# Expert weight loads on the sync queue: split into smaller DMAs, moved later in the attention loop, with the matching waits

A Trainium2 kernel in raw Bass, reviewed for correctness before it was run.

## The reference

~~~python
import numpy as np
import jax
import jax.numpy as jnp
def _softmax(x, axis=-1):
    return jax.nn.softmax(x, axis=axis)
def _gelu(x):
    return jax.nn.gelu(x, approximate=True)
def _silu(x):
    return jax.nn.silu(x)
def _sigmoid(x):
    return jax.nn.sigmoid(x)
def _layernorm(x, axis=-1, eps=1e-05):
    m = jnp.mean(x, axis=axis, keepdims=True)
    v = jnp.var(x, axis=axis, keepdims=True)
    return (x - m) / jnp.sqrt(v + eps)
def _scatter_add(tgt, idx, src, axis=0):
    return tgt.at[idx].add(src)
def _segment_sum(src, seg, n):
    return jax.ops.segment_sum(src, seg, n)
kernel_name = 'mk_conv_attn_hybrid_d2_conv_nchw512_r2_e72106'
def setup_inputs(seed: int=0):
    np.random.seed(seed)
    _w = jnp.asarray
    def _rec_inputs():
        import jax
        import jax.numpy as jnp
        _gk = jax.random.key(seed)
        x = 7.22e-05 + 1 * jax.random.normal(jax.random.fold_in(_gk, 1), (4, 256, 32, 32), jnp.float32)
        return x
    x = _rec_inputs()
    def _L0_conv_setup():
        import jax, jax.numpy as jnp
        import numpy as np
        B, C, H, W = (4, 256, 32, 32)
        C8 = C // 8
        key = jax.random.key(seed)
        ks = jax.random.split(key, 8)
        s = 0.02
        return {'x': jax.random.normal(ks[0], (B, C, H, W), dtype=jnp.float32), 'wq': jax.random.normal(ks[1], (C8, C), dtype=jnp.float32) * s, 'bq': jax.random.normal(ks[2], (C8,), dtype=jnp.float32) * s, 'wk': jax.random.normal(ks[3], (C8, C), dtype=jnp.float32) * s, 'bk': jax.random.normal(ks[4], (C8,), dtype=jnp.float32) * s, 'wv': jax.random.normal(ks[5], (C, C), dtype=jnp.float32) * s, 'bv': jax.random.normal(ks[6], (C,), dtype=jnp.float32) * s, 'gamma': jax.random.normal(ks[7], (1,), dtype=jnp.float32)}
    _L0_conv_all = _L0_conv_setup()
    _L0_conv_in = {k: v for k, v in _L0_conv_all.items() if k in ('wq', 'bq', 'wk', 'bk', 'wv', 'bv', 'gamma')}
    del _L0_conv_all
    def _L1_attn_setup():
        import jax, jax.numpy as jnp
        import numpy as np
        B, N, D_IN, D_OUT = (8, 1024, 256, 256)
        MEM_SIZE = 32
        def make_memory(num_steps, memory_size_internal):
            i = jnp.arange(num_steps)[:, None]
            j = jnp.arange(num_steps)[None, :]
            diff = i - j
            band = (diff > 0) & (diff <= memory_size_internal - 1)
            return jnp.where(band, diff, 0).astype(jnp.float32)
        key = jax.random.key(seed)
        k1, k2, k3, k4 = jax.random.split(key, 4)
        limit = float(np.sqrt(6.0 / (D_IN + D_OUT)))
        return {'input_data': jax.random.normal(k1, (B, N, D_IN), dtype=jnp.float32), 'W1': jax.random.uniform(k2, (D_IN, D_OUT), minval=-limit, maxval=limit, dtype=jnp.float32), 'W2': jax.random.uniform(k3, (D_IN, D_OUT), minval=-limit, maxval=limit, dtype=jnp.float32), 'bias': jax.random.normal(k4, (D_OUT,), dtype=jnp.float32)}
    _L1_attn_all = _L1_attn_setup()
    _L1_attn_in = {k: v for k, v in _L1_attn_all.items() if k in ('W1', 'W2', 'bias')}
    del _L1_attn_all
    def _L1_ffn_setup():
        import jax, jax.numpy as jnp
        import numpy as np
        TOP_K = 2
        key = jax.random.key(seed)
        k1, k2, k3, k4 = jax.random.split(key, 4)
        B, S, d = (4, 1024, 256)
        E, H = (32, 64)
        x = jax.random.normal(k1, (B, S, d), dtype=jnp.float32)
        expert_sel = jax.random.normal(k2, (E, d), dtype=jnp.float32) / np.sqrt(d).astype(np.float32)
        keys = jax.random.normal(k3, (E, d, H), dtype=jnp.float32) / np.sqrt(d).astype(np.float32)
        values = jax.random.normal(k4, (E, H, d), dtype=jnp.float32) / np.sqrt(E * H).astype(np.float32)
        return {'x': x, 'expert_sel': expert_sel, 'keys': keys, 'values': values}
    _L1_ffn_all = _L1_ffn_setup()
    _L1_ffn_in = {k: v for k, v in _L1_ffn_all.items() if k in ('expert_sel', 'keys', 'values')}
    del _L1_ffn_all
    return {'x': x, 'L0_conv_wq': _L0_conv_in['wq'], 'L0_conv_bq': _L0_conv_in['bq'], 'L0_conv_wk': _L0_conv_in['wk'], 'L0_conv_bk': _L0_conv_in['bk'], 'L0_conv_wv': _L0_conv_in['wv'], 'L0_conv_bv': _L0_conv_in['bv'], 'L0_conv_gamma': _L0_conv_in['gamma'], 'L1_attn_W1': _L1_attn_in['W1'], 'L1_attn_W2': _L1_attn_in['W2'], 'L1_attn_bias': _L1_attn_in['bias'], 'L1_ffn_expert_sel': _L1_ffn_in['expert_sel'], 'L1_ffn_keys': _L1_ffn_in['keys'], 'L1_ffn_values': _L1_ffn_in['values']}
def reference(x, L0_conv_wq, L0_conv_bq, L0_conv_wk, L0_conv_bk, L0_conv_wv, L0_conv_bv, L0_conv_gamma, L1_attn_W1, L1_attn_W2, L1_attn_bias, L1_ffn_expert_sel, L1_ffn_keys, L1_ffn_values):
    import jax
    import jax.numpy as jnp
    def _L0_conv_ref(x, wq, bq, wk, bk, wv, bv, gamma):
        import jax, jax.numpy as jnp
        import numpy as np
        B, C, H, W = (4, 256, 32, 32)
        C8 = C // 8
        b, c, h, w = x.shape
        q = jnp.einsum('bchw,oc->bohw', x, wq) + bq[None, :, None, None]
        k = jnp.einsum('bchw,oc->bohw', x, wk) + bk[None, :, None, None]
        v = jnp.einsum('bchw,oc->bohw', x, wv) + bv[None, :, None, None]
        qf = q.reshape(b, c // 8, h * w)
        kf = k.reshape(b, c // 8, h * w)
        energy = jnp.einsum('bci,bcj->bij', qf, kf).reshape(b, h, w, h, w)
        attn = jax.nn.softmax(energy, axis=-1)
        out = jnp.einsum('bchk,bhwkv->bcwv', v, attn)
        return gamma * out + x
    def _L1_attn_ref(input_data, W1, W2, bias):
        import jax, jax.numpy as jnp
        import numpy as np
        B, N, D_IN, D_OUT = (8, 1024, 256, 256)
        MEM_SIZE = 32
        def make_memory(num_steps, memory_size_internal):
            i = jnp.arange(num_steps)[:, None]
            j = jnp.arange(num_steps)[None, :]
            diff = i - j
            band = (diff > 0) & (diff <= memory_size_internal - 1)
            return jnp.where(band, diff, 0).astype(jnp.float32)
        num_steps = input_data.shape[1]
        memory = make_memory(num_steps, MEM_SIZE + 1)
        h_hatt = jnp.einsum('nm,bmd->bnd', memory, input_data)
        h = jnp.einsum('bnd,de->bne', input_data, W1)
        h = h + jnp.einsum('bnd,de->bne', h_hatt, W2) + bias
        return h
    def _L1_ffn_ref(x, expert_sel, keys, values):
        import jax, jax.numpy as jnp
        import numpy as np
        TOP_K = 2
        B, S, d = x.shape
        E = keys.shape[0]
        xt = x.reshape(-1, d)
        T = xt.shape[0]
        sel = jax.nn.sigmoid(xt @ expert_sel.T)
        sel_val, sel_idx = jax.lax.top_k(sel, TOP_K)
        w = jnp.zeros((T, E), dtype=xt.dtype).at[jnp.arange(T)[:, None], sel_idx].add(sel_val)
        h = jax.nn.relu(jnp.einsum('td,edh->teh', xt, keys))
        out = jnp.einsum('teh,te,ehv->tv', h, w, values)
        return out.reshape(B, S, -1)
    def _gn(v, G=32, eps=1e-05):
        B_, C_, H_, W_ = v.shape
        g = v.reshape(B_, G, C_ // G, H_, W_)
        m = jnp.mean(g, axis=(2, 3, 4), keepdims=True)
        s = jnp.var(g, axis=(2, 3, 4), keepdims=True)
        return ((g - m) / jnp.sqrt(s + eps)).reshape(v.shape)
    def _ln_c(v, eps=1e-06):
        m = jnp.mean(v, axis=1, keepdims=True)
        s = jnp.var(v, axis=1, keepdims=True)
        return (v - m) / jnp.sqrt(s + eps)
    def _ln_t(v, eps=1e-05):
        m = jnp.mean(v, axis=-1, keepdims=True)
        s = jnp.var(v, axis=-1, keepdims=True)
        return (v - m) / jnp.sqrt(s + eps)
    def _to_tokens(v):
        B_, C_, H_, W_ = v.shape
        return v.reshape(B_, C_, H_ * W_).transpose(0, 2, 1)
    def _from_tokens(t, like):
        B_, C_, H_, W_ = like.shape
        return t.transpose(0, 2, 1).reshape(B_, C_, H_, W_)
    x = _L0_conv_ref(x, L0_conv_wq, L0_conv_bq, L0_conv_wk, L0_conv_bk, L0_conv_wv, L0_conv_bv, L0_conv_gamma)
    t = _to_tokens(x)
    t = t + _L1_attn_ref(_ln_t(t), L1_attn_W1, L1_attn_W2, L1_attn_bias)
    t = t + _L1_ffn_ref(_ln_t(t), L1_ffn_expert_sel, L1_ffn_keys, L1_ffn_values)
    x = _from_tokens(t, x)
    return x
_drawn_inputs = setup_inputs
def setup_inputs(seed=0):
    import zlib
    import numpy as np
    out = dict(_drawn_inputs(seed))
    spreads = {}
    factors = {'L0_conv_wq': 6.889,
     'L0_conv_bq': 8.0,
     'L0_conv_wk': 6.755,
     'L0_conv_bk': 8.0,
     'L1_attn_W1': 6.166,
     'L1_attn_bias': 6.704,
     'L1_ffn_expert_sel': 8.0,
     'L1_ffn_keys': 8.0,
     'L1_ffn_values': 8.0}
    for name, (base, spread) in spreads.items():
        noise = np.random.default_rng([zlib.crc32(name.encode()), seed]).standard_normal(out[name].shape)
        drawn = base * np.exp(spread * noise) if base else spread * noise
        out[name] = jnp.asarray(drawn.astype(out[name].dtype))
    for name, factor in factors.items():
        out[name] = (out[name] * factor).astype(out[name].dtype)
    return out
~~~

## The kernel before

This version passed the check below.

Parts that the change does not touch are left out, as marked.

~~~python
import concourse.bass as bass
from concourse import mybir
from contextlib import ExitStack
F32 = mybir.dt.float32
F32R = mybir.dt.float32r
BF16 = mybir.dt.bfloat16
I32 = mybir.dt.int32
U32 = mybir.dt.uint32
ALU = mybir.AluOpType
ACT = mybir.ActivationFunctionType
AX = mybir.AxisListType
P = 128
B, C, H, W = 4, 256, 32, 32
HW = H * W
N = B * HW
TB = HW // P
NT = N // P
CH = C // P
QK = C // 8
WT = P // H
KB = W // WT
REACH = 32
NE, HID = 32, 64
CAP = N + P
ROW = C + 4
ID, WEIGHT, MEAN = C, C + 1, C + 2
HALF = P // 2
QUARTER = P // 4
SLOT_TILES = -(-(2 * N + NE * (QUARTER - 1)) // P)
MIN_FULL = (2 * N - NE * (P - 1)) // P
GROUP = 4
NB = 4
XB = 8
EARLY = 3
BY_ACT = 8
AHEAD = 5
FIRST_BY_SP = 2
SUMS = 4
SUM_ROWS = 8
TAIL_ROWS = 6
IN_PLACE = N - TAIL_ROWS * P
BLK = 8
LN_EPS = 1e-5
PB = NE * (HALF // BLK) // P
PR = NE * BLK // P
FILL_WARM = 6
DRAIN_WARM = 3
PLAN_WARM = 8
FIRST_WARM = 9
WARM = 14
PADROW = 2 * N
S_AV, S_TURN, S_MIX, S_NORM2, S_ROUTE, S_POS, S_SEND = 1, 2, 3, 4, 5, 6, 7
LAST = S_SEND
RB = 5
END_COPY = 6
LAST_FULL = 4
Q_STEP, K_STEP = 2, 3
def attention_moe(nc, x_cm, x_key, x_tok, wqk4, bqk4, wvT, bv, gamma, w1, w2, bias, selT, keys, values, out):
    slots_d = nc.dram_tensor("slot_rows", [NE * CAP + P, ROW], F32, kind="Internal").ap()
    with ExitStack() as ctx:
        def sb(name, shape, dt=F32):
            return ctx.enter_context(nc.sbuf_tensor(name, shape, dt))
        def ps(name, shape, dt=F32):
            return ctx.enter_context(nc.psum_tensor(name, shape, dt))
        def sem(name):
            return ctx.enter_context(nc.semaphore(name))
        wqk = sb("wqk", [P, CH, 5 * QK])
        bqk = sb("bqk", [4 * QK, 2])
        wv = sb("wv", [P, CH, C])
        gbv = sb("gbv", [P, C])
        gam = sb("gam", [P, 1])
        w12_hi = sb("w12_hi", [P, CH, 2, C], F32R)
        w12_lo = sb("w12_lo", [P, CH, 2, C], F32R)
        biasb = sb("biasb", [P, C])
        sels = sb("sels", [P, CH, NE])
        keys_s = sb("keys_s", [P, CH, NE, HID])
        values_s = sb("values_s", [P, NE, C])
        ident = sb("ident", [P, P])
        band = sb("band", [P, 2 * P])
        band_r = sb("band_r", [P, 2 * P], F32R)
        upper = sb("upper", [P, P], BF16)
        ones_b = sb("ones_b", [P, P], BF16)
        ones_f = sb("ones_f", [P, 4 * NE])
        warm = sb("warm", [P, 512], BF16)
        unused = sb("unused", [P, 1])
        iota_e = sb("iota_e", [P, 2, NE])
        lbase = sb("lbase", [P, 4, NE])
        ebase = lbase[:, 0, :]
        entry = sb("entry", [P, 2])
        twice = sb("twice", [P, 1])
        out_ids = sb("out_ids", [P, NT, 2])
        pad_rows = sb("pad_rows", [P, BLK, ROW])
        half_neg = sb("half_neg", [P, 1])
        xc_or_xin = sb("xc_or_xin", [P, max(2 * CH * HW, NB * GROUP * ROW)])
        xc = xc_or_xin[:, 0:2 * CH * HW].rearrange("p (b a n) -> p b a n", b=2, a=CH)
        q_s = sb("q_s", [P, 2, TB, H])
        k_s = sb("k_s", [P, 2, WT, KB, W])
        k_once = sb("k_once", [P, KB * W])
        vT = sb("vT", [P, 2, KB, C])
        xt = sb("xt", [P, 4, C])
        prob = sb("prob", [P, 2, KB * WT, W])
# ... lines 102 to 175 left out
        QV = far - (-(XB - NB) * GROUP * ROW // C)
# ... lines 177 to 181 left out
        kk = k_s.rearrange("p b g j v -> p b (g j v)")
        kk_two = kk[:, :, 0:GROUP * CH * HID].rearrange("p b (w a n) -> p b w a n", w=GROUP // 2, a=CH)
        kk_half = kk.rearrange("p b (k a n) -> p b k a n", k=GROUP, a=CH)
        hT = q_s.rearrange("p b t h -> p (b t h)").rearrange("p (b k n) -> p b k n", b=2, k=GROUP // 2)
# ... lines 186 to 192 left out
        X = ps("X", [P, 2048])
        bank = [X[:, i * 512:(i + 1) * 512] for i in range(4)] + [ps(f"bank{i}", [P, 512])[:, :] for i in range(4, 8)]
        E = X.rearrange("p (w c) -> p w c", w=WT)[:, :, 0:KB * W]
# ... lines 196 to 209 left out
        H_half = [bank[2 + b].rearrange("p (k n) -> p k n", k=GROUP) for b in range(2)]
        Y_p = [[bank[i + side].rearrange("p (k n) -> p k n", k=GROUP // 2) for side in range(2)] for i in (6, 4)]
        ld_wqk, ld_bqk, ld_first = sem("ld_wqk"), sem("ld_bqk"), [sem(f"ld_first{c}") for c in range(2)]
        ld_wv, ld_wmix, ld_bcast, ld_keys = sem("ld_wv"), sem("ld_wmix"), sem("ld_bcast"), sem("ld_keys")
        ld_xc = [sem(f"ld_xc{i}") for i in range(2)]
        ld_xk = sem("ld_xk")
# ... lines 216 to 252 left out
        GROUPS = SLOT_TILES // GROUP
        NO_PAD_GROUPS = MIN_FULL // GROUP
        WHOLE_GROUPS = (2 * N - NE * (P - QUARTER)) // P // GROUP
        QUARTER_GROUPS = GROUPS - NE * QUARTER // P // GROUP
        def parts(n):
            return 1 if n < WHOLE_GROUPS else 2 if n < QUARTER_GROUPS else 4
        def rows_loaded(n):
            return 16 * GROUP * sum(parts(m) for m in range(n % XB, n + 1, XB))
        def row_buffer(n):
            return xin[:, n % XB] if n % XB < NB else xin_far[:, n % XB - NB]
        def tail_rows(r):
            return out[r * N + IN_PLACE:(r + 1) * N, :].rearrange("(p k) e -> p (k e)", k=TAIL_ROWS)
        def tail_half(i):
            return slice(i * TAIL_ROWS * C // 2, (i + 1) * TAIL_ROWS * C // 2)
        def sent_before(n):
            return 16 * GROUP * (n // NB)
        def all_sent(i):
            return 16 * GROUP * len(range(i, GROUPS, NB))
        def side_of(k):
            return slice((k % 2) * HID, (k % 2 + 1) * HID)
        def entries(what, n):
            if parts(n) == 4:
# ... lines 275 to 286 left out
        def quarter_keys(n, k, two):
            return pads_as_keys[:, two, k] if n == QUARTER_GROUPS else kk_half[:, two, k]
        def quarter_values(n, k, two):
            return t2[:, QV + two * GROUP + k, :] if n == QUARTER_GROUPS else vv_half[:, two, k, :]
        def proj_work(s):
            b, j = s // TB + 1, s % TB
            return (b, j) if s >= 0 and b < B else None
        def end_copied(t):
            return 0 <= t < NT - LAST_FULL and t % TB < TB - 1
        def ends_copied(t):
            return len([n for n in range(t % 2, t + 1, 2) if end_copied(n)])
        def k_made(b):
            return 2 + b
        def tile(s, lag):
            return s - lag if 0 <= s - lag < NT else None
        def tiles(s, lag):
            if lag not in (S_MIX, S_NORM2, S_ROUTE):
                return [s - lag] if 0 <= s - lag < NT else []
            if s - lag == NT - 2:
                return [NT - 2, NT - 1]
            return [s - lag] if 0 <= s - lag < NT - 2 else []
        def hz_at(t):
            return bank[1 + t % 2] if t >= NT - 2 else hz_p
        def u2T_at(t):
            return bank[3][:, 0:C].rearrange("p (a n) -> p a n", a=CH) if t == NT - 1 else t2_p
        def pos_at():
            return bank[0][:, C:C + NE]
        def h_at(t):
            return hz_at(t)[:, 0:C]
        def z_at(t):
            return hz_at(t)[:, C:2 * C]
        def xc_loads(b):
            return 16 * (b // 2 + b % 2)
        def v_no(b, j):
            return b * KB + j
        def v_at(b, j):
            return bank[4][:, C:2 * C] if (b, j) == (1, 0) else v_p
        block = ctx.enter_context(nc.Block())
        @block.sync
        def _(sp):
            half = "(a p) n -> p a n"
            sp.dma_start(wqk[:, :, :], wqk4.rearrange(half, p=P)).then_inc(ld_wqk, 16)
            for c in range(2):
                sp.dma_start(xc[:, 0, :, c * HW // 2:(c + 1) * HW // 2],
                             x_cm[:, c * HW // 2:(c + 1) * HW // 2].rearrange(half, p=P)).then_inc(ld_first[c], 16)
            sp.dma_start(bqk[:, :], bqk4).then_inc(ld_bqk, 16)
            sp.dma_start(wv[:, :, :], wvT.rearrange(half, p=P)).then_inc(ld_wv, 16)
            sp.dma_start(gbv[:, :], bv.to_broadcast([P, C])).then_inc(ld_bcast, 16)
            sp.dma_start(gam[:, :], gamma.to_broadcast([P, 1])).then_inc(ld_bcast, 16)
            sp.dma_start(biasb[:, :], bias.to_broadcast([P, C])).then_inc(ld_bcast, 16)
            sp.dma_start(xc[:, 1, :, :], x_cm[:, HW:2 * HW].rearrange(half, p=P)).then_inc(ld_xc[1], 16)
            sp.dma_start(w12[:, 0], w1.rearrange(half, p=P)).then_inc(ld_wmix, 16)
            sp.dma_start(w12[:, 1], w2.rearrange(half, p=P)).then_inc(ld_wmix, 16)
            sp.dma_start(sels[:, :, :], selT.rearrange(half, p=P)).then_inc(ld_wmix, 16)
            def load_key_tokens(b):
                after(sp, k_mm, k_made(b - 1) if b > 1 else 0)
                sp.dma_start(xk[:, :, :], x_key[:, b * HW:(b + 1) * HW].rearrange(half, p=P)).then_inc(ld_xk, 16)
            load_key_tokens(1)
            def spread_k(b):
                sp.wait_ge(k_out, k_made(b))
                after(sp, e_mm, TB * (b - 1))
                for c in range(WT):
                    for g in range(WT):
                        sp.dma_start(k_s[c * QK:(c + 1) * QK, b % 2, g].rearrange("p j v -> p (j v)"),
                                     k_once[g * QK:(g + 1) * QK, :]).then_inc(k_spread, 16)
            def copy_end(t):
                sp.wait_ge(z_lo_done, t + 1)
                after(sp, h_mm, t)
                for part, z in enumerate((z_hi, z_lo)):
                    sp.dma_start(z_end[part * REACH:(part + 1) * REACH, t % 2, :].bitcast(F32),
                                 z[P - REACH:P, t % 3, :].bitcast(F32)).then_inc(z_ended[t % 2], 16)
            for t in range(NT):
                if t == 4:
                    sp.dma_start(keys_s[:, :, :, :], keys.rearrange("(a p) e h -> p a e h", p=P)).then_inc(ld_keys, 16)
                    for side in range(2):
                        sp.dma_start(values_s[side * HID:(side + 1) * HID, :, :], values).then_inc(ld_keys, 16)
                if t >= 4:
                    sp.wait_ge(t1_done, t - 3)
                sp.dma_start(xt[:, t % 4, :], x_tok[t * P:(t + 1) * P, :]).then_inc(ld_xt[t % 4], 16)
                if end_copied(t - END_COPY):
                    copy_end(t - END_COPY)
                if t % TB == TB - 1 and t // TB + 1 < B:
                    spread_k(t // TB + 1)
                b = t // TB + 2
                if t % TB == 6 and b < B:
                    load_key_tokens(b)
                if t % TB == 4 and 2 <= b < B:
                    sp.wait_ge(v_mm, v_no(b - 2, KB - 1) + 1)
                    sp.wait_ge(q_mm, b - 1)
                    sp.wait_ge(k_mm, k_made(b - 2))
                    sp.dma_start(xc[:, b % 2, :, :],
                                 x_cm[:, b * HW:(b + 1) * HW].rearrange(half, p=P)).then_inc(ld_xc[b % 2], 16)
            for t in range(NT - END_COPY, NT):
                if end_copied(t):
                    copy_end(t)
            sp.wait_ge(const_done, 1)
            sp.dma_start(slots_d[NE * CAP:NE * CAP + P, :], pad_rows[:, 0, :]).then_inc(spare_done, 16)
            sp.wait_ge(spare_done, 16)
            sp.wait_ge(sched_out, 1)
            starts = [sp.alloc_register(f"start{k}") for k in range(4 * (GROUP - 1))]
            def load_group(n):
                if n == 0:
                    start = loaded(sp, starts[:FIRST_BY_SP], entries(1, n)[:, 0:2 * FIRST_BY_SP:2], NE * CAP)
                    for i in range(RB):
                        sp.wait_ge(scattered[i], 2 * 16 * len(range(i, NT, RB)))
                elif parts(n) == 1:
                    start = loaded(sp, starts[:GROUP], entries(1, n)[:, ::2], NE * CAP)
                else:
                    start = loaded(sp, starts[:parts(n) * (GROUP - 1)], entries(1, n)[:, 0:parts(n) * (GROUP - 1)], NE * CAP)
                if n == NB:
                    sp.wait_ge(u2_copied, NT)
                if n >= XB:
                    sp.wait_ge(cols_out, 2 * (n - XB) + 2)
                    sp.wait_ge(rebuilt, n - XB + 1)
                for k in range(FIRST_BY_SP if n == 0 else GROUP - 1 if n >= BY_ACT else GROUP):
                    if parts(n) == 1:
                        sp.dma_start(row_buffer(n)[:, k, :], slots_d[bass.ds(start[k], P), :]).then_inc(ld_rows[n % XB], 16)
                    else:
                        size = P // parts(n)
                        for r in range(parts(n)):
                            sp.dma_start(row_buffer(n)[r * size:(r + 1) * size, k, :],
                                         slots_d[bass.ds(start[parts(n) * k + r], size), :]).then_inc(ld_rows[n % XB], 16)
            for n in range(GROUPS):
                if n == NO_PAD_GROUPS:
                    sp.wait_ge(pads_done, 16 * (PB + PR))
                load_group(n)
            for i in range(NB):
# ... lines 414 to 420 left out
        def _(pool):
# ... lines 422 to 541 left out
            for r in range(2):
                g.memset(hT_half[r * HID:(r + 1) * HID, :, :, (1 - r) * HALF:(2 - r) * HALF], 0.0).then_inc(zeroed, 1)
            pool.wait_ge(padr_done, 2)
            blocks_d = slots_d.rearrange("(n k) c -> n (k c)", k=BLK)
# ... lines 546 to 577 left out
        def _(act):
# ... lines 579 to 642 left out
            for s in range(NT):
# ... lines 644 to 659 left out
                if s == 0:
                    act.wait_ge(ld_wmix, 48)
                    a.activation(w12_hi[:, :, :, :], w12_as, ACT.Copy).then_inc(w_hi_done, 1)
                    act.wait_ge(const_done, 1)
                    for side in range(2):
                        a.activation(band_end[side * REACH:(side + 1) * REACH, :], band[P - REACH:P, P:2 * P], ACT.Copy)
                    a.activation(band_r[:, :], band[:, :], ACT.Copy).then_inc(band_done, 1)
                work = proj_work(s)
# ... lines 668 to 719 left out
            second_copy(NT - 1)
            columns_written(NT - 1)
            def transposed(n):
                for q in range(2):
                    act.wait_ge(T_mm, 2 * n + q + 1)
                    if n >= 2:
                        act.wait_ge(H_mm, n - 1)
                    a.activation(uT[:, n % 2, 2 * q:2 * q + 2], T_p[q], ACT.Copy).then_inc(T_out, 1)
            def residual(n):
                after(act, y_sent[n % NB], sent_before(n))
                act.wait_ge(ld_rows[n % XB], rows_loaded(n))
                for k in range(GROUP):
                    done = a.activation(yb[:, n % NB, k, :], row_buffer(n)[:, k, 0:C], ACT.Identity,
                                        bias=row_buffer(n)[:, k, MEAN:MEAN + 1], scale=row_buffer(n)[:, k, MEAN + 1:MEAN + 2])
                done.then_inc(rebuilt, 1)
            experts = [act.alloc_register(f"keys_expert{k}") for k in range(4 * GROUP)]
            last_starts = [act.alloc_register(f"last_start{k}") for k in range(4)]
            def load_last_tile(n):
                at = entry_of(n, GROUP - 1, 0)
                start = loaded(act, last_starts[:parts(n)], entries(1, n)[:, at:at + parts(n)], NE * CAP)
                if n == BY_ACT:
                    act.wait_ge(pads_done, 16 * (PB + PR))
                act.wait_ge(cols_out, 2 * (n - XB) + 2)
                act.wait_ge(rebuilt, n - XB + 1)
                for r in range(parts(n)):
                    size = P // parts(n)
                    a.dma_start(row_buffer(n)[r * size:(r + 1) * size, GROUP - 1, :],
                                slots_d[bass.ds(start[r], size), :]).then_inc(ld_rows[n % XB], 16)
            def keys_copied(n):
                expert = loaded(act, experts[:entry_of(n, GROUP, 0)], entries(0, n), NE - 1)
                if n >= 2:
                    act.wait_ge(H_mm, n - 1)
                for k in range(GROUP):
                    for r in range(parts(n)):
                        done = a.activation(keys_at(n, k, r), keys_s[:, :, bass.ds(expert[entry_of(n, k, r)], 1), :].rearrange(
                            "p a e n -> p a (e n)"), ACT.Copy)
                done.then_inc(keys_out, 1)
            act.wait_ge(sched_out, 1)
            first_starts = [act.alloc_register(f"first_start{k}") for k in range(FIRST_BY_SP, GROUP)]
            start = loaded(act, first_starts, entries(1, 0)[:, 2 * FIRST_BY_SP::2], NE * CAP)
            for i in range(RB):
                act.wait_ge(scattered[i], 2 * 16 * len(range(i, NT, RB)))
            act.wait_ge(spare_done, 16)
            for k in range(FIRST_BY_SP, GROUP):
                a.dma_start(row_buffer(0)[:, k, :], slots_d[bass.ds(start[k - FIRST_BY_SP], P), :]).then_inc(ld_rows[0], 16)
            act.wait_ge(ld_keys, 48)
            keys_copied(0)
            transposed(0)
            for n in range(EARLY):
                residual(n)
                keys_copied(n + 1)
                transposed(n + 1)
            transposed(EARLY + 1)
            for n in range(EARLY, GROUPS):
                if n + 1 < GROUPS:
                    keys_copied(n + 1)
                residual(n)
                if BY_ACT <= n + AHEAD < GROUPS:
                    load_last_tile(n + AHEAD)
                if n + 2 < GROUPS:
                    transposed(n + 2)
            for i in range(NB):
                act.wait_ge(y_sent[i], all_sent(i))
            a.dma_start(tail[:, 1], tail_rows(1)).then_inc(ld_tail[1], 16)
            act.wait_ge(tail_added, 2)
            act.wait_ge(stored, 16 * SUMS)
            a.dma_start(tail_rows(0)[:, tail_half(1)], tail[:, 0, tail_half(1)]).then_inc(tail_stored, 16)
        @block.vector
        def _(dve):
            v = nc.vector
            def first_k_evac(c):
                dve.wait_ge(k_mm, c + 1)
                v.tensor_scalar(k_s[:, 0, :, :, c * W // 2:(c + 1) * W // 2],
                                first_k_p[c].rearrange("p (v j g) -> p g j v", g=WT, j=KB),
                                bqk[:, 0:1], None, ALU.add).then_inc(k_out, 1)
            def v_evac(b, j):
                dve.wait_ge(v_mm, v_no(b, j) + 1)
                after(dve, av_mm, TB * (b - 1))
                src = first_v_p[j % len(first_v_p)] if b == 0 else v_at(b, j)
                v.scalar_tensor_tensor(out=vT[:, b % 2, j, :], in0=src, scalar=gam[:, 0:1], in1=gbv[:, :],
                                       op0=ALU.mult, op1=ALU.add).then_inc(v_out, 1)
            v.memset(warm[:, :], 0.0).then_inc(warm_ready, 1)
            v.memset(z_end[2 * REACH:P, :, :].bitcast(F32), 0.0)
            v.memset(band_end[2 * REACH:P, :].bitcast(F32), 0.0).then_inc(end_clear, 1)
            dve.wait_ge(ld_bqk, 16)
            for c in range(2):
                first_k_evac(c)
            def z_low(t):
                dve.wait_ge(z_hi_done, t + 1)
                v.tensor_tensor(z_lo[:, t % 3], z_at(t), z_hi[:, t % 3].bitcast(F32), ALU.subtract).then_inc(z_lo_done, 1)
            def first_sum(t):
# ... lines 811 to 1071 left out
            def hidden(n):
                dve.wait_ge(H_mm, n + 1)
                if n >= 2:
                    dve.wait_ge(Y_mm, n - 1)
                if parts(n) == 4:
                    for r in range(2):
                        v.memset(hT_half[side_of(r), n % 2, :, QUARTER + r * QUARTER:2 * QUARTER + r * QUARTER], 0.0)
                for r in range(2):
                    side = side_of(r)
                    if parts(n) == 1:
                        v.tensor_scalar(hT[side, n % 2], H_two[n % 2][side, :, r, :], 0.0, None, ALU.max).then_inc(hid_out, 1)
                    elif parts(n) == 4:
                        into, given = (x.rearrange("p k (j q s) -> p k j q s", j=2, q=2) for x in (hT_half[side, n % 2], H_half[n % 2][side]))
                        v.tensor_scalar(into[:, :, :, r], given[:, :, :, r], 0.0, None, ALU.max).then_inc(hid_out, 1)
                    else:
                        tokens = slice(r * HALF, (r + 1) * HALF)
                        v.tensor_scalar(hT_half[side, n % 2, :, tokens], H_half[n % 2][side, :, tokens], 0.0, None,
                                        ALU.max).then_inc(hid_out, 1)
            def columns(n):
                dve.wait_ge(ld_rows[n % XB], rows_loaded(n))
                after(dve, y_sent[n % NB], sent_before(n - NB))
                v.tensor_copy(dest[:, n % (2 * NB), :], row_buffer(n)[:, :, ID]).then_inc(cols_out, 1)
                v.tensor_copy(wgt[:, n % (2 * NB), :], row_buffer(n)[:, :, WEIGHT]).then_inc(cols_out, 1)
            def weighted(n):
                dve.wait_ge(cols_out, 2 * n + 2)
                dve.wait_ge(rebuilt, n + 1)
                dve.wait_ge(Y_mm, n + 1)
                for k in range(GROUP):
                    v.scalar_tensor_tensor(out=yb[:, n % NB, k, :], in0=Y_p[n % 2][k % 2][:, k // 2, :],
                                           scalar=wgt[:, n % (2 * NB), k:k + 1], in1=yb[:, n % NB, k, :],
                                           op0=ALU.mult, op1=ALU.add).then_inc(y_out, 1)
            experts = [dve.alloc_register(f"values_expert{k}") for k in range(4 * GROUP)]
            def values_copied(n):
                expert = loaded(dve, experts[:entry_of(n, GROUP, 0)], entries(0, n), NE - 1)
                if n >= 2:
                    dve.wait_ge(Y_mm, n - 1)
                if n == QUARTER_GROUPS:
                    dve.wait_ge(u2_copied, NT)
                for k in range(GROUP):
                    for r in range(parts(n)):
                        side = side_of(k if parts(n) == 1 else r)
                        into = (vv[side, n % 2, k // 2, 0, :] if parts(n) == 1 else vv_half[side, n % 2, k, :] if parts(n) == 2
                                else quarter_values(n, k, r // 2)[side])
                        done = v.tensor_copy(into, values_s[side, bass.ds(expert[entry_of(n, k, r)], 1), :].rearrange("p e n -> p (e n)"))
                done.then_inc(values_out, 1)
            dve.wait_ge(ld_keys, 48)
            for i in range(RB):
                dve.wait_ge(scattered[i], 2 * 16 * len(range(i, NT, RB)))
            values_copied(0)
            for n in range(EARLY):
                columns(n)
                hidden(n)
                weighted(n)
                values_copied(n + 1)
            for n in range(EARLY, GROUPS):
                if n > EARLY:
                    weighted(n - 1)
                hidden(n)
                columns(n)
                if n + 1 < GROUPS:
                    values_copied(n + 1)
            weighted(GROUPS - 1)
            for r in range(2):
                dve.wait_ge(ld_tail[r], 16)
            for i in range(2):
                v.tensor_tensor(tail[:, 0, tail_half(i)], tail[:, 0, tail_half(i)], tail[:, 1, tail_half(i)],
                                ALU.add).then_inc(tail_added, 1)
        @block.tensor
        def _(pe):
            m = nc.tensor
            def first_k_proj(c):
                for a in range(CH):
                    mm = m.matmul(first_k_p[c], wqk[:, a, 0:4 * QK], xc[:, 0, a, c * 512:(c + 1) * 512],
                                  start=(a == 0), stop=(a == CH - 1))
                mm.then_inc(k_mm, 1)
            def k_proj(b):
                pe.wait_ge(ld_xk, 16 * b)
                for a in range(CH):
                    tokens = xk[:, a, :].rearrange("p (g n) -> p g n", g=WT)
                    for g in range(WT):
                        mm = m.matmul(qk_p[g * QK:(g + 1) * QK, :], wqk[:, a, 0:QK], tokens[:, g],
                                      start=(a == 0), stop=(a == CH - 1))
                mm.then_inc(k_mm, 1)
            def q_proj(b, dst):
                for a in range(CH):
                    tokens = xc[:, b % 2, a, :].rearrange("p (t w h) -> p w t h", w=WT, h=H)
                    for c in range(WT):
                        mm = m.matmul(dst[c * QK:(c + 1) * QK, :], wqk[:, a, 4 * QK:5 * QK], tokens[:, c],
                                      start=(a == 0), stop=(a == CH - 1))
                mm.then_inc(q_mm, 1)
            def v_proj(b, j, dst):
# ... lines 1163 to 1165 left out
                for i, (x, w) in enumerate(terms):
                    mm = m.matmul(dst, x, w, start=(i == 0), stop=(i == len(terms) - 1))
                mm.then_inc(v_mm, 1)
            def first_v_proj(j):
                after(pe, v_out, max(0, j + 1 - len(first_v_p)))
                if j == 1:
                    pe.wait_ge(k_out, 1)
                elif j == 2:
                    pe.wait_ge(k_out, 2)
                elif j == 3:
                    pe.wait_ge(q_out, 1)
                v_proj(0, j, first_v_p[j % len(first_v_p)])
            pe.wait_ge(warm_ready, 1)
            for _ in range(FIRST_WARM):
# ... lines 1180 to 1185 left out
            def energies(t):
# ... lines 1187 to 1190 left out
                if b == 0:
                    pe.wait_ge(k_out, k_made(b))
                else:
                    pe.wait_ge(k_spread, 16 * WT * WT * b)
                for c in range(WT):
                    for g in range(WT):
                        at = slice(c * QK, (c + 1) * QK)
                        mm = m.matmul(E[g * H:(g + 1) * H, c, :], q_s[at, b % 2, tb, :],
                                      k_s[at, b % 2, g].rearrange("p j v -> p (j v)"), start=True, stop=True)
# ... lines 1200 to 1222 left out
            def mix(t):
                pe.wait_ge(uT_lo_done, t + 1)
                if t < NT - 2:
                    after(pe, t2_done, t)
                else:
                    pe.wait_ge(centred, NT)
                pe.wait_ge(w_lo_done, 1)
                terms = [(u, w, a) for a in range(CH) for u, w in ((uT_hi, w12_hi), (uT_hi, w12_lo), (uT_lo, w12_hi))]
                for i, (u, w, a) in enumerate(terms):
                    mm = m.matmul(hz_at(t), u[:, t % 2, a, :], w[:, a].rearrange("p s n -> p (s n)"),
                                  start=(i == 0), stop=(i == len(terms) - 1))
                mm.then_inc(hz_mm, 1)
            def second_turn(t):
                pe.wait_ge(u2_done, t + 1)
                if t < NT - 1:
                    after(pe, u2T_out, t)
                    after(pe, ex_done, t)
                else:
                    pe.wait_ge(centred, NT)
                for a in range(CH):
                    mm = m.transpose(u2T_at(t)[:, a, :], rows[:, t % RB, 0, a * P:(a + 1) * P], ident[:, :])
                mm.then_inc(u2T_mm, 1)
            def memory(t):
# ... lines 1246 to 1254 left out
                for i, (b_, z) in enumerate(terms):
                    mm = m.matmul(h_at(t), b_, z, start=False, stop=(i == len(terms) - 1), skip_group_check=True)
                mm.then_inc(h_mm, 1)
            def logits(t):
# ... lines 1259 to 1263 left out
            def attend(t):
                b = t // TB
                pe.wait_ge(prob_done, t + 1)
                pe.wait_ge(v_out, min(t + 1 + TB, B * KB) if t > 0 else KB)
                after(pe, t1_done, t)
                pr = prob[:, t % 2].rearrange("p (j w) v -> p j (w v)", w=WT)
# ... lines 1270 to 1278 left out
            for s in range(NT):
# ... lines 1280 to 1296 left out
                if work and work[1] in (Q_STEP, K_STEP):
                    b, j = work
                    after(pe, uT_lo_done, s - S_TURN)
                    if j == Q_STEP:
                        q_proj(b, qk_p)
                    else:
                        pe.wait_ge(q_out, b + 1)
                        k_proj(b)
# ... lines 1305 to 1311 left out
                        pe.wait_ge(v_out, 6)
                    v_proj(work[0], work[1], v_at(work[0], work[1]))
                for t in tiles(s, S_TURN):
                    if work and work[1] == Q_STEP:
                        pe.wait_ge(q_out, work[0] + 1)
                    elif work and work[1] == K_STEP:
                        pe.wait_ge(k_out, k_made(work[0]))
                    turn(t)
            def kept_warm(n):
                pe.wait_ge(t1_done, NT)
                for _ in range(n):
                    m.matmul(bank[7], ones_b[:, :], warm[:, :], start=True, stop=True)
            attend(NT - 1)
            memory(NT - 4)
            second_turn(NT - 5)
            turn(NT - 2)
            positions(NT - 6)
            mix(NT - 3)
            mix(NT - 2)
            logits(NT - 5)
            memory(NT - 3)
            memory(NT - 2)
            turn(NT - 1)
            second_turn(NT - 4)
            positions(NT - 5)
            logits(NT - 4)
            mix(NT - 1)
            second_turn(NT - 3)
            positions(NT - 4)
            kept_warm(DRAIN_WARM)
            memory(NT - 1)
            logits(NT - 3)
            second_turn(NT - 2)
            positions(NT - 3)
            logits(NT - 2)
            kept_warm(DRAIN_WARM)
            second_turn(NT - 1)
            positions(NT - 2)
            logits(NT - 1)
            positions(NT - 1)
            for _ in range(PLAN_WARM):
                m.matmul(bank[7], ones_b[:, :], warm[:, :], start=True, stop=True)
            pe.wait_ge(sched_done, 4)
            m.matmul(sched_p, sched[:, :], ident[:, :], start=True, stop=True).then_inc(sched_mm, 1)
            pe.wait_ge(sched_out, 1)
            pe.wait_ge(ld_keys, 48)
            for _ in range(WARM):
                m.matmul(bank[7], ones_b[:, :], warm[:, :], start=True, stop=True)
            def transposes(n):
                pe.wait_ge(ld_rows[n % XB], rows_loaded(n))
                for q in range(2):
                    if n >= 1:
                        pe.wait_ge(T_out, 2 * (n - 1) + q + 1)
                    for k in (2 * q, 2 * q + 1):
                        for a in range(CH):
                            mm = m.transpose(T_p[q][:, k % 2, a, :], row_buffer(n)[:, k, a * P:(a + 1) * P], ident[:, :])
                    mm.then_inc(T_mm, 1)
            def hidden(n):
                pe.wait_ge(T_out, 2 * n + 2)
                pe.wait_ge(keys_out, n + 1)
                if n >= 2:
                    pe.wait_ge(hid_out, 2 * (n - 1))
                if parts(n) == 1:
                    for two in range(GROUP // 2):
                        pair = slice(2 * two, 2 * two + 2)
                        for a in range(CH):
                            mm = m.matmul(H_two[n % 2][:, two], kk_two[:, n % 2, two, a, :], uT[:, n % 2, pair, a, :],
                                          start=(a == 0), stop=(a == CH - 1))
                elif parts(n) == 2:
                    for k in range(GROUP):
                        for a in range(CH):
                            mm = m.matmul(H_half[n % 2][:, k], kk_half[:, n % 2, k, a, :], uT[:, n % 2, k, a, :],
                                          start=(a == 0), stop=(a == CH - 1))
                else:
                    for k in range(GROUP):
                        for two in range(2):
                            slots = slice(two * HALF, (two + 1) * HALF)
                            for a in range(CH):
                                mm = m.matmul(H_half[n % 2][:, k, slots], quarter_keys(n, k, two)[:, a, :], uT[:, n % 2, k, a, slots],
                                              start=(a == 0), stop=(a == CH - 1))
                mm.then_inc(H_mm, 1)
            def outputs(n):
                pe.wait_ge(hid_out, 2 * n + 2)
                pe.wait_ge(values_out, n + 1)
                if n >= 2:
                    pe.wait_ge(y_out, GROUP * (n - 1))
                if n == WHOLE_GROUPS:
                    pe.wait_ge(zeroed, 2)
                if parts(n) == 4:
                    for k in range(GROUP):
                        for two in range(2):
                            slots = slice(two * HALF, (two + 1) * HALF)
                            mm = m.matmul(Y_p[n % 2][k % 2][slots, k // 2, :], hT_half[:, n % 2, k, slots],
                                          quarter_values(n, k, two), start=True, stop=True)
                for k in range(GROUP if parts(n) < 4 else 0):
                    h, w = ((hT[side_of(k), n % 2, k // 2], vv[side_of(k), n % 2, k // 2, 0, :]) if parts(n) == 1
                            else (hT_half[:, n % 2, k], vv_half[:, n % 2, k, :]))
                    mm = m.matmul(Y_p[n % 2][k % 2][:, k // 2, :], h, w, start=True, stop=True)
                mm.then_inc(Y_mm, 1)
# ... lines 1411 to 1429 left out
def kernel(**inputs):
# ... lines 1431 to 1435 left out
    laid = {
# ... lines 1437 to 1440 left out
        "bqk4": np.stack([np.tile(a["L0_conv_bk"], 4), np.tile(a["L0_conv_bq"], 4)], axis=1),
# ... lines 1442 to 1447 left out
        "selT": a["L1_ffn_expert_sel"].T,
        "keys": a["L1_ffn_keys"].transpose(1, 0, 2),
        "values": a["L1_ffn_values"].transpose(1, 0, 2),
    }
    laid = {k: np.ascontiguousarray(v) for k, v in laid.items()}
    nc = bacc.Bacc("TRN2", target_bir_lowering=False, num_devices=1)
    args = [nc.dram_tensor(k, v.shape, mybir.dt.from_np(v.dtype), kind="ExternalInput").ap() for k, v in laid.items()]
    args.append(nc.dram_tensor("out", [2 * N, C], F32, kind="ExternalOutput").ap())
# ... lines 1456 to 1460 left out
~~~

## The change

The three large expert-weight DMAs at tile 4 become six smaller ones: the two channel halves of the keys, and two expert halves of the values for each partition side. They are issued at the tiles in `EXPERT_LOADS`, so that the loads of tokens, key spreads and band ends on the same DMA engines are not stuck behind one 6 MiB burst. The weights are still needed only after routing, so the three engines wait there for the larger total on `ld_keys`.

~~~diff
--- before.py
+++ after.py
@@ -52,8 +52,9 @@
 S_AV, S_TURN, S_MIX, S_NORM2, S_ROUTE, S_POS, S_SEND = 1, 2, 3, 4, 5, 6, 7
 LAST = S_SEND
 RB = 5
 END_COPY = 6
+EXPERT_LOADS = (9, 11, 13, 17, 19, 21)
 LAST_FULL = 4
 Q_STEP, K_STEP = 2, 3
 def attention_moe(nc, x_cm, x_key, x_tok, wqk4, bqk4, wvT, bv, gamma, w1, w2, bias, selT, keys, values, out):
     slots_d = nc.dram_tensor("slot_rows", [NE * CAP + P, ROW], F32, kind="Internal").ap()
@@ -354,18 +355,22 @@
                 after(sp, h_mm, t)
                 for part, z in enumerate((z_hi, z_lo)):
                     sp.dma_start(z_end[part * REACH:(part + 1) * REACH, t % 2, :].bitcast(F32),
                                  z[P - REACH:P, t % 3, :].bitcast(F32)).then_inc(z_ended[t % 2], 16)
+            def load_experts(i):
+                if i < CH:
+                    sp.dma_start(keys_s[:, i, :, :], keys[i * P:(i + 1) * P]).then_inc(ld_keys, 16)
+                else:
+                    side, of = (i - CH) // 2, slice((i - CH) % 2 * NE // 2, ((i - CH) % 2 + 1) * NE // 2)
+                    sp.dma_start(values_s[side * HID:(side + 1) * HID, of, :], values[:, of, :]).then_inc(ld_keys, 16)
             for t in range(NT):
-                if t == 4:
-                    sp.dma_start(keys_s[:, :, :, :], keys.rearrange("(a p) e h -> p a e h", p=P)).then_inc(ld_keys, 16)
-                    for side in range(2):
-                        sp.dma_start(values_s[side * HID:(side + 1) * HID, :, :], values).then_inc(ld_keys, 16)
                 if t >= 4:
                     sp.wait_ge(t1_done, t - 3)
                 sp.dma_start(xt[:, t % 4, :], x_tok[t * P:(t + 1) * P, :]).then_inc(ld_xt[t % 4], 16)
                 if end_copied(t - END_COPY):
                     copy_end(t - END_COPY)
+                if t in EXPERT_LOADS:
+                    load_experts(EXPERT_LOADS.index(t))
                 if t % TB == TB - 1 and t // TB + 1 < B:
                     spread_k(t // TB + 1)
                 b = t // TB + 2
                 if t % TB == 6 and b < B:
@@ -761,9 +766,9 @@
                 act.wait_ge(scattered[i], 2 * 16 * len(range(i, NT, RB)))
             act.wait_ge(spare_done, 16)
             for k in range(FIRST_BY_SP, GROUP):
                 a.dma_start(row_buffer(0)[:, k, :], slots_d[bass.ds(start[k - FIRST_BY_SP], P), :]).then_inc(ld_rows[0], 16)
-            act.wait_ge(ld_keys, 48)
+            act.wait_ge(ld_keys, 16 * len(EXPERT_LOADS))
             keys_copied(0)
             transposed(0)
             for n in range(EARLY):
                 residual(n)
@@ -1113,9 +1118,9 @@
                         into = (vv[side, n % 2, k // 2, 0, :] if parts(n) == 1 else vv_half[side, n % 2, k, :] if parts(n) == 2
                                 else quarter_values(n, k, r // 2)[side])
                         done = v.tensor_copy(into, values_s[side, bass.ds(expert[entry_of(n, k, r)], 1), :].rearrange("p e n -> p (e n)"))
                 done.then_inc(values_out, 1)
-            dve.wait_ge(ld_keys, 48)
+            dve.wait_ge(ld_keys, 16 * len(EXPERT_LOADS))
             for i in range(RB):
                 dve.wait_ge(scattered[i], 2 * 16 * len(range(i, NT, RB)))
             values_copied(0)
             for n in range(EARLY):
@@ -1353,9 +1358,9 @@
                 m.matmul(bank[7], ones_b[:, :], warm[:, :], start=True, stop=True)
             pe.wait_ge(sched_done, 4)
             m.matmul(sched_p, sched[:, :], ident[:, :], start=True, stop=True).then_inc(sched_mm, 1)
             pe.wait_ge(sched_out, 1)
-            pe.wait_ge(ld_keys, 48)
+            pe.wait_ge(ld_keys, 16 * len(EXPERT_LOADS))
             for _ in range(WARM):
                 m.matmul(bank[7], ones_b[:, :], warm[:, :], start=True, stop=True)
             def transposes(n):
                 pe.wait_ge(ld_rows[n % XB], rows_loaded(n))
~~~

## The check

The check is the build for the chip, then a run in the instruction-level simulator with its race detector on. The run must end, and the outputs must be finite and agree with the reference within bounds. The ways it can end:

A. it passes
B. a data race: two accesses to the same memory (SBUF, PSUM or DRAM) that nothing orders, a PSUM bank conflict among them
C. a semaphore race: a wait that different increments can meet, or an increment or clear that is not ordered with a wait and can change what the wait sees
D. deadlock or hang: instructions wait on each other for ever, whether the build finds the cycle, the simulator stops, or the run times out
E. NaN or inf turns up in an output or on the way
F. wrong values: finite, but they differ from the reference by more than the check allows
G. a read of memory that was never written or still holds another tile's data, or an access out of bounds
H. the build refuses the kernel: no space, an operand or instruction that the hardware rules do not allow, or a check of the builder such as low-precision accumulation
I. the chip stops the program with an error

## The review, before the run

**Coverage of `keys_s`.** `keys` reaches the kernel as (d, E, H) = [256, 32, 64]. For `i` = 0 and 1, `keys_s[:, i, :, :]` takes `keys[i * P:(i + 1) * P]`, which is [128, 32, 64] on both sides. That is the mapping of the old rearrange `"(a p) e h -> p a e h"`, with `a` = `i`. Both halves are written.

**Coverage of `values_s`.** `values` is (H, E, d) = [64, 32, 256]. For `i` = 2, 3, 4, 5, `(i - CH) // 2` gives sides 0, 0, 1, 1. `(i - CH) % 2 * NE // 2` groups as `(((i - CH) % 2) * NE) // 2`, so the slices are 0:16, 16:32, 0:16, 16:32. Destination and source are both [64, 16, 256]. The four pieces are disjoint and fill all 128 partitions and 32 experts. Register-indexed reads such as `values_s[side, bass.ds(expert[...], 1), :]` therefore cannot reach an unwritten expert.

**Trip count.** `NT` is 32 and every entry of `EXPERT_LOADS` is below it and distinct. `EXPERT_LOADS.index(t)` yields 0 to 5 once each, which equals `CH` + 4 pieces. The old `t == 4` block is gone, so nothing is loaded twice.

**Semaphore count.** Six DMAs at 16 give 96, and `16 * len(EXPERT_LOADS)` is 96. ACT, DVE and PE all changed from 48 to that total. Out-of-order completion of the six is harmless, because 96 can be reached only when all six have finished. A wait left at 48 would not by itself show that all six had finished; none is visible. No other increment of `ld_keys` is visible.

**Readers.** `keys_s` is read in ACT's `keys_copied` and `values_s` in DVE's `values_copied`. The first call of each follows that engine's own wait for 96, and later calls follow in program order. PE reads only the copies, behind `keys_out` and `values_out`.

**Buffer reuse.** Both tensors are separate `sb(...)` allocations, and no view of either appears in the visible code. The old loads at tile 4 had no effective wait ahead of them: `load_key_tokens(1)` passes 0 to `after`, and the first `t1_done` wait came after the block. An earlier use of the same bytes would already have raced. The later start can only collide with a reader that skips `ld_keys`, and none is shown.

**Deadlock.** The new DMAs add no wait to SP. They sit behind waits that were already in the loop, among them `t1_done >= t - 3`, and `copy_end`'s `z_lo_done` and `h_mm`. The last load is at tile 21. The three consumers wait only after the routing schedule: ACT and PE wait for `sched_out` first, and DVE waits at the start of its expert phase. SP itself waits for `sched_out` only after the loop. No attention-phase step depends on `ld_keys`, so no cycle forms.

**Neighbouring SP transfers.** `xt`, `z_end`, `k_s`, `xk` and `xc` keep their own semaphores and their waits. Their order relative to one another is unchanged. Their timing moves, but no wait relied on the expert DMAs having been issued earlier.

**DMA rules.** Source and destination are both F32 and the partition comes from dim 0. Each keys row is an 8 KiB contiguous run and each values row a 16 KiB run. With 128 or 64 as the outer dimension the descriptor counts are far below the 65,535 limit given in the Trainium skill's DMA page. Integer and partial indexing of this kind is already used (`xc[:, 1, :, :]`, `w12[:, 0]`).

**Numerics.** The same bytes land in the same places, so no arithmetic changes.

**Least trust.** The weakest point is the omitted code, mainly in the pool block and the ACT loop. A remaining threshold of 48 there, or a hidden alias of `keys_s` or `values_s`, would break the argument. The visible uses form a complete producer and consumer set, which makes that unlikely.

Chances: A 94%, B 1.5%, C 1.5%, D 1%, E 0.3%, F 0.5%, G 0.4%, H 0.6%, I 0.2%.

Forecast: A

## The result

The version passed the check. It also gave the right result on a Trainium2 chip.

## Which parts matter

Each of these was run through the same check:

- the change without its part at lines 765 to 765 (from `act.wait_ge(ld_keys, 48)`) of the kernel before: passed the check
- the change without its part at lines 1117 to 1117 (from `dve.wait_ge(ld_keys, 48)`) of the kernel before: passed the check

## Why

**The six pieces make up the two tensors.** For `i` = 0 and 1, `keys_s[:, i, :, :]` takes `keys[i * P:(i + 1) * P]`, which is [128, 32, 64] on both sides. For `i` = 2 to 5, `side` is 0, 0, 1, 1 and `of` is 0:16, 16:32, 0:16, 16:32. The values pieces are disjoint and cover both 64-partition sides and all 32 experts. Each of the six pieces is 1 MiB, so the 6 MiB total is unchanged.

A slip in `of`, such as using the first half twice, would leave experts 16 to 31 unwritten. A copy through `bass.ds(expert[...], 1)` would then read memory that was never written. That variant was not run.

**The counts match.** `NT` is 32, and the six entries 9, 11, 13, 17, 19 and 21 are distinct and all below it. Each is met once, so `ld_keys` ends at 6 × 16 = 96, which is `16 * len(EXPERT_LOADS)`.

An entry of 32 or more would leave the semaphore at 80. SP would finish its tile loop with one piece never issued. ACT, DVE and PE, each further along its own stream, would wait for 96 without end. That variant was not run.

**The order of write and read.** In each engine's code the wait precedes the first read: ACT's wait comes before `keys_copied(0)`, and DVE's wait before `values_copied(0)`. The Trainium skill's page "DMA: Bandwidth & Descriptors" states that completions are not first-in first-out per issuing engine, and that DMAs in flight on one semaphore can fill each other's count. On `ld_keys` by itself, only the full sum therefore proves that all six have landed. PE's visible matmuls read copies behind `keys_out` and `values_out`, not `keys_s` or `values_s`.

**Progress.** The new loads add no wait to SP. The last is issued on the trip `t` = 21, and ten more tile trips follow before SP reaches `sp.wait_ge(sched_out, 1)`. The visible waits on `ld_keys` all stand after the attention phase.

The six trips also miss the other large SP work: `xc` loads at 4 and 12, `load_key_tokens` at 6 and 14, `spread_k` at 7, 15 and 23.

**What the partial runs decide.** With ACT's wait left at 48 the check still passed, and so it did with DVE's wait left at 48. Neither of these two raised thresholds is needed on its own for this check to pass.

In issue order, three completions of 16 are the two keys halves and the first values piece. For ACT, a count of 48 in that order would already cover `keys_s`, the only expert tensor it is seen to read. For DVE it would not, because three values pieces remain.

Time may explain the right values: the loads are issued at least ten tile trips before SP's loop ends, so the data had probably landed. Time does not by itself explain why no race was reported, because the check counts accesses that nothing orders. Some further edge, in lines left out or in the detector's own model of a queue, may order the two. The runs do not show which. PE's wait left at 48, and several waits left at 48 together, were not run.

## On a chip

The version gave the right result on a Trainium2 chip. A simulator pass alone leaves open the order in which six DMAs sharing `ld_keys` complete, which the Trainium skill's page "DMA: Bandwidth & Descriptors" says is not fixed by the issuing engine. Waiting for all 96 covers any order, whereas the variants with a 48 are shown only under the check.

## The review in hindsight

The forecast was right. The deciding steps were the expansion of `load_experts(i)` for all six values, which shows full and disjoint coverage, and the sum of six increments of 16 against `16 * len(EXPERT_LOADS)`.

One sentence should not be read as a forecast of failure. Under "Least trust" the review says a remaining threshold of 48 in the omitted code "would break the argument". Two runs left a 48 in a visible wait, one in ACT and one in DVE, and both passed the check. The sentence is right about what the semaphore proves, but a failure of the check does not follow.

The review could have compared the issue order with each reader. `keys_s` is filled by the first two pieces, so three completions in order already cover ACT. It could also have weighed the ten tile trips between the last load and the end of SP's loop, which make stale values less likely but whose time alone does not order the accesses. Its sentence that a wait left at 48 would not by itself show that all six had finished stands as a statement about what the wait guarantees. It is not a prediction of what the check reports.

## What to carry to other kernels

When one DMA is split into several, expand the piece index by hand, confirm that the pieces tile the destination, and recount the semaphore at every wait. When DMAs in flight together share a semaphore, wait for the sum of all their increments, because a smaller count by itself does not say which of them landed. A pass is not proof that a threshold is high enough: here two runs with one wait left at half the total also passed.
